# A change to a kernel

A Trainium2 kernel in Tile for eight cores. Each change is traced through the code before it is run; then its result is given, and at the end why.

## The inputs

From the reference program:

~~~python
kernel_name = 'mk_cond_seq_d2_seqx_r2_c563f6'
~~~

The reference program's inputs, by name, type and shape, before any split over the cores:

~~~text
x: bfloat16 [8, 512, 512]
cond_2048: bfloat16 [8, 1024]
mask_BxSx1_fk1: bfloat16 [8, 512, 1]
mask_BxS_ff1: bfloat16 [8, 512]
L0_cond_ln_w: bfloat16 [512]
L0_cond_ln_b: bfloat16 [512]
L0_cond_Wq: bfloat16 [512, 512]
L0_cond_bq: bfloat16 [512]
L0_cond_Wk: bfloat16 [512, 512]
L0_cond_bk: bfloat16 [512]
L0_cond_Wv: bfloat16 [512, 512]
L0_cond_bv: bfloat16 [512]
L0_cond_W_emb: bfloat16 [1024, 1024]
L0_cond_b_emb: bfloat16 [1024]
L0_cond_ln2_w: bfloat16 [512]
L0_cond_ln2_b: bfloat16 [512]
L0_cond_W_out: bfloat16 [512, 512]
L0_cond_b_out: bfloat16 [512]
L1_cond_norm_w: bfloat16 [512]
L1_cond_norm_b: bfloat16 [512]
L1_cond_q_w: bfloat16 [512, 512]
L1_cond_q_b: bfloat16 [512]
L1_cond_k_w: bfloat16 [512, 512]
L1_cond_k_b: bfloat16 [512]
L1_cond_v_w: bfloat16 [512, 512]
L1_cond_v_b: bfloat16 [512]
L1_cond_emb_w: bfloat16 [1024, 1024]
L1_cond_emb_b: bfloat16 [1024]
L1_cond_sb_norm_w: bfloat16 [512]
L1_cond_sb_norm_b: bfloat16 [512]
L1_cond_out_w: bfloat16 [512, 512]
L1_cond_out_b: bfloat16 [512]
~~~

## The kernel

This version passes the check below. Parts that the changes do not touch are left out, as marked.

~~~python
from concourse import bass, mybir
from concourse.libnrt import PhysicalAddress, get_dma_mask_from_physical, logical_to_physical_core_id
BF = mybir.dt.bfloat16
F32 = mybir.dt.float32
ALU = mybir.AluOpType
ACTF = mybir.ActivationFunctionType
AX = mybir.AxisListType
P = 128
T = 512
D = 512
NT = 4
EPS = 1e-5
def input_shard_spec():
    b = ("core_a", "core_b", "hbm")
    return {
        "x": (b, None, None),
        "cond_2048": (b, None),
        "mask_BxSx1_fk1": (b, None, None),
        "mask_BxS_ff1": (b, None),
    }
SAFE_LO, SAFE_HI = 1e-30, 1e30
SAFE_SCORE2 = 3600.0
def kernel(tc, ins, outs):
    nc = tc.nc
    out = outs[0]
    V, S, G, PE = nc.vector, nc.scalar, nc.gpsimd, nc.tensor
    branch_engines = [mybir.EngineType.PE, mybir.EngineType.DVE, mybir.EngineType.Activation]
    import contextlib
    with contextlib.ExitStack() as ctx:
        cst = ctx.enter_context(tc.sbuf_pool(name="cst", bufs=1))
# ... lines 31 to 34 left out
        psA = ctx.enter_context(tc.psum_pool(name="psA", bufs=2))
        psB = ctx.enter_context(tc.psum_pool(name="psB", bufs=4))
        def bank(dt=F32):
            if dt == F32:
                return psB.tile([P, 512], F32, name="bk", tag="bk")
            return psB.tile([P, 1024], BF, name="bkh", tag="bk")
        x_sb = act.tile([P, NT, D], BF, name="x_sb")
# ... lines 42 to 58 left out
        rowsA = cst.tile([16, P], BF, name="rowsA")
        rowsB = cst.tile([64, P], BF, name="rowsB")
        NA = load_rows(rowsA, ["L0_cond_ln_w", "L0_cond_ln_b", "mask_BxSx1_fk1", "L0_cond_bq"], nc.scalar, 0)
        def load_w(name, eng, pieces=2):
            w = wp.tile([P, 4, D], BF, name="w_" + name)
            src = ins[name].rearrange("(c p) d -> p c d", p=P)
            step = 4 // pieces
            for i in range(pieces):
                eng.dma_start(out=w[:, i * step:(i + 1) * step, :], in_=src[:, i * step:(i + 1) * step, :])
            return w
        def load_bc(ap, name, eng):
            t_ = cst.tile([P, D], BF, name=name)
            eng.dma_start(out=t_[:], in_=ap.to_broadcast([P, D]))
            return t_
# ... lines 73 to 77 left out
        bo0 = load_bc(ins["L0_cond_b_out"].rearrange("(o d) -> o d", o=1), "bo0", nc.sync)
        m1bc = load_bc(ins["mask_BxS_ff1"][:, :], "m1bc", nc.sync)
        bv1 = load_bc(ins["L1_cond_v_b"].rearrange("(o d) -> o d", o=1), "bv1", nc.sync)
        NB = load_rows(rowsB, ["mask_BxS_ff1", "cond_2048", "L0_cond_ln2_w", "L0_cond_ln2_b", "L0_cond_b_emb",
                               "L1_cond_norm_w", "L1_cond_norm_b", "L1_cond_q_b", "L1_cond_k_b",
                               "L1_cond_sb_norm_w", "L1_cond_sb_norm_b", "L1_cond_emb_b"], nc.sync, NA)
        def load_emb(name, eng):
            w = wp.tile([P, 8, 2 * D], BF, name="we_" + name, tag="we")
            src = ins[name].rearrange("(c p) d -> p c d", p=P)
            for i in range(4):
                eng.dma_start(out=w[:, 2 * i:2 * i + 2, :], in_=src[:, 2 * i:2 * i + 2, :])
            return w
        we0 = load_emb("L0_cond_W_emb", nc.sync)
        wo0 = load_w("L0_cond_W_out", nc.sync, 1)
        bq0r = cst.tile([1, D], BF, name="bq0r")
# ... lines 93 to 103 left out
        warm = cst.tile([P, D], BF, name="warm")
        V.memset(warm[:], 0.0)
        mhalf = cst.tile([P, NT], F32, name="mhalf")
        V.memset(mhalf[:], -0.5)
        ones1 = cst.tile([1, P], BF, name="ones1")
        V.memset(ones1[:], 1.0)
        onesc = cst.tile([P, 1], BF, name="onesc")
        V.memset(onesc[:], 1.0)
        mean = cst.tile([P, P], BF, name="mean")
        V.memset(mean[:], 1.0 / P)
        tiny = cst.tile([P, 1], F32, name="tiny")
        S.activation(out=tiny[:], in_=mhalf[:, 0:1], func=ACTF.Exp)
        ident = cst.tile([P, P], BF, name="ident")
# ... lines 117 to 119 left out
        pair = cst.tile([P, 2], BF, name="pair")
# ... lines 121 to 123 left out
        heads = cst.tile([P, 4], BF, name="heads")
# ... lines 125 to 127 left out
        att_bd = cst.tile([P, 4, P], BF, name="att_bd")
        V.memset(att_bd[:], 0.0)
        qM = act.tile([P, 4, 4, T], BF, name="qM")
        V.memset(qM[:, 0, :, :], 0.0)
        def keep_busy(n):
            wps = bank()
            for i in range(n):
                PE.matmul(wps[:], lhsT=warm[:, :P], rhs=warm[:], start=True, stop=True)
        keep_busy(15)
        colA = cst.tile([P, NA], F32, name="colA")
        colB = cst.tile([P, NB], F32, name="colB")
        def columns(rows, n, col):
            colp = bank(BF)
            PE.transpose(colp[:, :n], rows[:n, :], ident[:n, :n])
            S.activation(out=col[:], in_=colp[:, :n], func=ACTF.Copy)
        def cvs(name):
            a, r = where[name]
            return colA[:, a:a + r] if a < NA else colB[:, a - NA:a - NA + r]
        def cv(name, c):
            return cvs(name)[:, c:c + 1]
        class Norm:
            def __init__(self, src, z, tag, zsrc=None, chunks=1):
                self.src, self.z, self.tag, self.chunks = src, z, tag, chunks
                self.zsrc = src if zsrc is None else zsrc
                self.mv = rot.tile([P, 2], F32, name="mv", tag="mv" + tag)
                self.st = rot.tile([P, chunks, 6], F32, name="stt", tag="stt" + tag)
                self.rs = rot.tile([P, 1], F32, name="rs", tag="rs" + tag)
            def moments(self):
                for k in range(self.chunks):
                    self.chunk(k)
            def chunk(self, k):
                w = D // self.chunks
                V.bn_stats(out=self.st[:, k, :], in_=self.src[:, k * w:(k + 1) * w])
            def gathered(self):
                V.bn_aggr(out=self.mv[:], in_=self.st[:])
            def rstd(self):
                V.tensor_scalar(out=self.mv[:, 1:2], in0=self.mv[:, 1:2], scalar1=EPS, scalar2=None, op0=ALU.add)
                G.tensor_tensor(out=self.rs[:], in0=self.mv[:, 1:2], in1=mhalf[:, 0:1], op=ALU.pow)
            def apply(self):
                V.tensor_scalar(out=self.z, in0=self.zsrc, scalar1=self.mv[:, 0:1], scalar2=self.rs[:], op0=ALU.subtract, op1=ALU.mult)
        def stats(*norms):
            for f in (Norm.moments, Norm.gathered, Norm.rstd):
                for n_ in norms:
                    f(n_)
        def turned(z, tiles):
            wd = P * len(tiles)
            tps = []
            for c2 in range(2):
                tp = bank(BF)
                for ci in range(2):
                    c = 2 * c2 + ci
                    for i, t in enumerate(tiles):
                        PE.transpose(tp[:, ci * wd + i * P: ci * wd + (i + 1) * P], z[:, t, c * P:(c + 1) * P], ident[:])
                tps.append(tp)
            return tps
        def transposed(z, w, b, dst, tiles, only_act=False):
            wd = P * len(tiles)
            n0 = tiles[0] * P
            tps = turned(z, tiles)
            for c in (0, 2, 1, 3):
                src = tps[c // 2][:, (c % 2) * wd:(c % 2 + 1) * wd]
                d = dst[:, c, n0:n0 + wd]
                if c < 2 and not only_act:
                    V.tensor_scalar(out=d, in0=src, scalar1=w(c), scalar2=b(c), op0=ALU.mult, op1=ALU.add)
                else:
                    S.activation(out=d, in_=src, func=ACTF.Identity, scale=w(c), bias=b(c))
        def mask_weight(mbc, name, tag):
            mm = cst.tile([P, 1], F32, name="mm" + tag)
            V.tensor_reduce(out=mm[:], in_=mbc[:], axis=AX.X, op=ALU.max)
            em = cst.tile([P, NT], F32, name="em" + tag)
            V.tensor_scalar(out=em[:], in0=cvs(name), scalar1=mm[:], scalar2=1e6, op0=ALU.subtract, op1=ALU.mult)
            emb = cst.tile([P, NT], BF, name="embb" + tag)
            S.activation(out=emb[:], in_=em[:], func=ACTF.Exp)
            emv = cst.tile([P, NT], F32, name="emv" + tag)
            V.tensor_tensor(out=emv[:], in0=emb[:], in1=cvs(name), op=ALU.mult)
            return mm, emb, emv
        def value_bias(bv, emv, tag):
            bvm = act.tile([P, NT, D], BF, name="bvm" + tag, tag="bvm" + tag)
            for t in range(NT):
                G.tensor_tensor(out=bvm[:, t, :], in0=bv[:], in1=emv[:, t:t + 1].to_broadcast([P, D]), op=ALU.mult)
            return bvm
        def all_true(good, n, total, tag):
            rows = good.shape[0]
            fp = bank()
            PE.matmul(fp[0:1, :n], lhsT=onesc[:rows, :], rhs=good, start=True, stop=True)
            cnt = cst.tile([1, 1], F32, name="cnt" + tag)
            V.tensor_reduce(out=cnt[:], in_=fp[0:1, :n], axis=AX.X, op=ALU.add)
            flag = cst.tile([1, 1], mybir.dt.int32, name="flag" + tag)
            V.tensor_scalar(out=flag[:], in0=cnt[:], scalar1=total - 0.5, scalar2=None, op0=ALU.is_lt)
            return flag
        def unsafe(flag, label, engines=branch_engines):
            return tc.If(nc.values_load(flag[0:1, 0:1], engines=engines, min_val=0, max_val=1), label=label)
        def with_bias(src, bo, tag):
            xb = act.tile([P, NT, D], F32, name="xb" + tag, tag="xb")
            for t in range(NT):
                G.tensor_tensor(out=xb[:, t, :], in0=src[:, t, :], in1=bo[:], op=ALU.add)
            return xb
        z0 = act.tile([P, NT, D], BF, name="z0", tag="z")
        xnT = act.tile([P, 4, T], BF, name="xnT", tag="xnT")
        ek = act.tile([P, NT, D], BF, name="ek", tag="e1")
        vv = act.tile([P, NT, D], BF, name="vv", tag="e3")
        eqT = act.tile([P, 4, T], BF, name="eqT", tag="e2")
        sums = cst.tile([P, 36], F32, name="sums")
        rec = cst.tile([P, 36], F32, name="rec")
        y0 = act.tile([P, NT, D], BF, name="y0", tag="e4")
        lnw, lnb = (lambda c: cv("L0_cond_ln_w", c)), (lambda c: cv("L0_cond_ln_b", c))
        def key(t):
            kp = bank()
            for c in range(4):
                PE.matmul(kp[:], lhsT=xnT[:, c, t * P:(t + 1) * P], rhs=wk0[:, c, :], start=(c == 0), stop=(c == 3))
            S.activation(out=ek[:, t, :], in_=kp[:], func=ACTF.Exp)
        def query(j):
            qp = bank()
            for c in range(4):
                PE.matmul(qp[:], lhsT=wq0[:, c, j * P:(j + 1) * P], rhs=xnT[:, c, :], start=(c == 0), stop=(c == 3))
            S.activation(out=eqT[:, j, :], in_=qp[:], func=ACTF.Exp, bias=cv("L0_cond_bq", j))
        def value0(t):
            vp = bank()
            for c in range(4):
                PE.matmul(vp[:], lhsT=xnT[:, c, t * P:(t + 1) * P], rhs=wv0[:, c, :], start=(c == 0), stop=(c == 3))
            V.scalar_tensor_tensor(out=vv[:, t, :], in0=vp[:], scalar=emv0[:, t:t + 1], in1=bvm0[:, t, :], op0=ALU.mult, op1=ALU.add)
# ... lines 249 to 254 left out
        n0[1].rstd()
        n0[2].moments()
        n0[0].apply()
        n0[1].apply()
        n0[3].moments()
        n0[2].gathered()
        n0[3].gathered()
# ... lines 262 to 265 left out
        n0[2].apply()
        n0[3].apply()
        keep_busy(1)
        key(0)
        mm0, em0, emv0 = mask_weight(m0bc, "mask_BxSx1_fk1", "0")
        bvm0 = value_bias(bv0, emv0, "0")
        transposed(z0, lnw, lnb, xnT, [2, 3])
        key(1)
        key(2)
        key(3)
        for j in (1, 2):
            G.memset(qM[:, j, :, :], 0.0)
        value0(0)
        V.memset(qM[:, 3, :, :], 0.0)
        value0(1)
        sp = bank()
        for j in range(4):
            for t in range(NT):
                PE.matmul(sp[:, j:j + 1], lhsT=ek[:, t, j * P:(j + 1) * P], rhs=em0[:, t:t + 1], start=(t == 0), stop=(t == 3))
        V.tensor_copy(out=sums[:, 0:4], in_=sp[:, 0:4])
        V.reciprocal(out=rec[:, 0:4], in_=sums[:, 0:4])
        value0(2)
        value0(3)
        query(0)
        columns(rowsB, NB, colB)
        query(1)
        def mix_k():
            ap_ = bank()
            for j in range(4):
                for t in range(NT):
                    PE.matmul(ap_[:, j * P:(j + 1) * P], lhsT=ek[:, t, j * P:(j + 1) * P], rhs=vv[:, t, j * P:(j + 1) * P],
                              start=(t == 0), stop=(t == 3))
            ap3 = ap_[:].rearrange("p (j l) -> p j l", j=4)
            for hh in range(2):
                sl = slice(64 * hh, 64 * hh + 64)
                V.tensor_tensor(out=att_bd[sl, :, sl], in0=ap3[sl, :, sl],
                                in1=rec[sl, 0:4].unsqueeze(2).to_broadcast([64, 4, 64]), op=ALU.mult)
        def mixed(t):
            yp = bank()
            for j in range(4):
                PE.matmul(yp[:, j * P:(j + 1) * P], lhsT=eqT[:, j, t * P:(t + 1) * P], rhs=att_bd[:, j, :], start=True, stop=True)
            V.tensor_tensor(out=y0[:, t, :].rearrange("p (h d) -> p h d", h=8), in0=yp[:].rearrange("p (h d) -> p h d", h=8),
                            in1=rec[:, 4 + 8 * t:12 + 8 * t].unsqueeze(2).to_broadcast([P, 8, 64]), op=ALU.mult)
        mix_k()
        mm1, em1, emv1 = mask_weight(m1bc, "mask_BxS_ff1", "1")
        bvm1 = value_bias(bv1, emv1, "1")
        query(2)
        sig = cst.tile([P, 8], F32, name="sig")
        S.activation(out=sig[:], in_=cvs("cond_2048"), func=ACTF.Tanh, scale=0.5)
        V.tensor_scalar(out=sig[:], in0=sig[:], scalar1=1.0, scalar2=0.5, op0=ALU.add, op1=ALU.mult)
        silb = cst.tile([P, 8], BF, name="silb")
        V.tensor_tensor(out=silb[:], in0=sig[:], in1=cvs("cond_2048"), op=ALU.mult)
        query(3)
        va = act.tile([P, NT, 16, 33], BF, name="va")
        for t in range(NT):
            G.tensor_copy(out=va[:, t, :, 32:33], in_=em1[:, t:t + 1].unsqueeze(2).to_broadcast([P, 16, 1]))
        keep_busy(2)
        sq_ = bank()
        for j in range(4):
            for t in range(NT):
                o = t * 8 + 2 * j
                PE.matmul(sq_[:, o:o + 2], lhsT=eqT[:, j, t * P:(t + 1) * P], rhs=pair[:], start=True, stop=True)
        V.tensor_copy(out=sums[:, 4:36], in_=sq_[:, 0:32])
        good = cst.tile([P, 36], BF, name="good")
        low = cst.tile([P, 36], BF, name="low")
        V.reciprocal(out=rec[:, 4:36], in_=sums[:, 4:36])
        V.tensor_scalar(out=low[:], in0=sums[:], scalar1=SAFE_LO, scalar2=None, op0=ALU.is_gt)
        mixed(0)
        V.scalar_tensor_tensor(out=good[:], in0=sums[:], scalar=SAFE_HI, in1=low[:], op0=ALU.is_lt, op1=ALU.mult)
        flag0 = all_true(good[:], 36, 36.0 * P, "0")
        mixed(1)
        with unsafe(flag0, "l0"):
            mb = fbk.tile([1, T], F32, name="mb", tag="f_s")
            V.tensor_scalar(out=mb[:], in0=m0bc[0:1, :], scalar1=mm0[0:1, :], scalar2=1e6, op0=ALU.subtract, op1=ALU.mult)
            mbhi = fbk.tile([1, T], BF, name="mbhi", tag="f_p")
            V.tensor_copy(out=mbhi[:], in_=mb[:])
            mblo = fbk.tile([1, T], BF, name="mblo", tag="f_lo")
            V.tensor_tensor(out=mblo[:], in0=mb[:], in1=mbhi[:], op=ALU.subtract)
            fmax = fbk.tile([P, 8], F32, name="fmax", tag="f_max")
            for j in range(4):
                kp = bank()
                for c in range(4):
                    PE.matmul(kp[:], lhsT=wk0[:, c, j * P:(j + 1) * P], rhs=xnT[:, c, :], start=(c == 0), stop=False)
                PE.matmul(kp[:], lhsT=ones1[:], rhs=mbhi[:], start=False, stop=False)
                PE.matmul(kp[:], lhsT=ones1[:], rhs=mblo[:], start=False, stop=True)
                V.tensor_reduce(out=fmax[:, j:j + 1], in_=kp[:], axis=AX.X, op=ALU.max, negate=True)
                fe = fbk.tile([P, T], BF, name="fe", tag="f_e")
                S.activation(out=fe[:], in_=kp[:], func=ACTF.Exp, bias=fmax[:, j:j + 1], accum_out=sums[:, j:j + 1])
                tp = bank(BF)
                for t in range(NT):
                    PE.transpose(tp[:, t * P:(t + 1) * P], fe[:, t * P:(t + 1) * P], ident[:])
                V.tensor_copy(out=ek[:, :, j * P:(j + 1) * P], in_=tp[:, :512].rearrange("p (t d) -> p t d", t=4))
            for t in range(NT):
# ... lines 359 to 363 left out
                fm = fbk.tile([P, 8], F32, name="fm", tag="f_max")
                V.tensor_reduce(out=fm[:], in_=q3, axis=AX.X, op=ALU.max)
                fq = fbk.tile([P, D], F32, name="fq", tag="f_q")
                V.tensor_tensor(out=fq[:].rearrange("p (h d) -> p h d", h=8), in0=q3,
                                in1=fm[:].unsqueeze(2).to_broadcast([P, 8, 64]), op=ALU.subtract)
                fe = fbk.tile([P, D], BF, name="feq", tag="f_e")
# ... lines 370 to 384 left out
        def conditioning(we, be, lw, lb, tag):
            ep = bank()
            for j in range(8):
                for c in range(8):
                    PE.matmul(ep[:, j:j + 1], lhsT=we[:, c, j * P:(j + 1) * P], rhs=silb[:, c:c + 1], start=(c == 0), stop=(c == 7))
            e = cst.tile([P, 8], F32, name="e" + tag)
            V.tensor_tensor(out=e[:], in0=ep[:, :8], in1=cvs(be), op=ALU.add)
            A = cst.tile([P, 4], F32, name="A" + tag)
            B = cst.tile([P, 4], F32, name="B" + tag)
            V.scalar_tensor_tensor(out=A[:], in0=e[:, 0:4], scalar=1.0, in1=cvs(lw), op0=ALU.add, op1=ALU.mult)
            V.scalar_tensor_tensor(out=B[:], in0=e[:, 0:4], scalar=1.0, in1=cvs(lb), op0=ALU.add, op1=ALU.mult)
            V.tensor_tensor(out=B[:], in0=B[:], in1=e[:, 4:8], op=ALU.add)
            return A, B
        class Stylize:
            def __init__(self, y, z, tiles, A, B, wo, res, dst, tag, halves=False):
                self.__dict__.update(y=y, z=z, tiles=tiles, A=A, B=B, wo=wo, res=res, dst=dst, tag=tag, halves=halves)
                self.w = len(tiles) * P
            def stats(self):
                self.nm = [Norm(self.y[:, t, :], self.z[:, t, :], self.tag + str(i)) for i, t in enumerate(self.tiles)]
                stats(*self.nm)
            def apply(self):
                for n_ in self.nm:
                    n_.apply()
            def turn(self):
                w, A, B = self.w, self.A, self.B
                self.sT = rot.tile([P, 4, w], BF, name="sT", tag="sT")
                tps = turned(self.z, self.tiles)
                tp = [tps[c // 2][:, (c % 2) * w:(c % 2 + 1) * w] for c in range(4)]
                if not self.halves:
                    for c in range(4):
                        S.activation(out=self.sT[:, c, :], in_=tp[c], func=ACTF.Silu, scale=A[:, c:c + 1], bias=B[:, c:c + 1])
                    return
                self.u = rot.tile([P, 4, w], BF, name="u", tag="u")
                for c in range(4):
                    V.tensor_scalar(out=self.u[:, c, :], in0=tp[c], scalar1=A[:, c:c + 1], scalar2=B[:, c:c + 1], op0=ALU.mult, op1=ALU.add)
            def gate(self):
                th = rot.tile([P, 4, self.w], BF, name="th", tag="th")
                S.activation(out=th[:], in_=self.u[:], func=ACTF.Tanh)
                V.scalar_tensor_tensor(out=self.sT[:], in0=th[:], scalar=1.0, in1=self.u[:], op0=ALU.add, op1=ALU.mult)
            def project(self, i):
                t = self.tiles[i]
                op = bank()
                for c in range(4):
                    PE.matmul(op[:], lhsT=self.sT[:, c, i * P:(i + 1) * P], rhs=self.wo[:, c, :], start=(c == 0), stop=(c == 3))
                V.tensor_tensor(out=self.dst(t), in0=op[:], in1=self.res(t), op=ALU.add)
            def begin(self, out, i, res, bo, cols):
                PE.matmul(out, lhsT=mean[:], rhs=bo[:, cols], start=True, stop=False)
                PE.matmul(out, lhsT=ident[:], rhs=res[:, self.tiles[i], cols], start=False, stop=False)
            def finish(self, out, i, cols):
                for c in range(4):
                    PE.matmul(out, lhsT=self.sT[:, c, i * P:(i + 1) * P], rhs=self.wo[:, c, cols], start=False, stop=(c == 3))
        def value(t):
            vp = bank()
            for c in range(4):
                PE.matmul(vp[:], lhsT=xnT1[:, c, t * P:(t + 1) * P], rhs=wv1[:, c, :], start=(c == 0), stop=(c == 3))
            V.scalar_tensor_tensor(out=va[:, t, :, 0:32], in0=vp[:].rearrange("p (h d) -> p h d", h=16), scalar=emv1[:, t:t + 1],
                                   in1=bvm1[:, t, :].rearrange("p (h d) -> p h d", h=16), op0=ALU.mult, op1=ALU.add)
        nrm = cst.tile([P, 2], BF, name="nrm")
        sqq = act.tile([P, 4, T], BF, name="sqq", tag="e1")
        sqk = act.tile([P, 4, T], BF, name="sqk", tag="e3")
        def project_q(j):
            pp = bank()
            for c in range(4):
                PE.matmul(pp[:], lhsT=wq1[:, c, j * P:(j + 1) * P], rhs=xnT1[:, c, :], start=(c == 0), stop=(c == 3))
            q = rot.tile([P, T], BF, name="q", tag="q")
            V.tensor_scalar(out=q[:], in0=pp[:], scalar1=cv("L1_cond_q_b", j), scalar2=None, op0=ALU.add)
            for h in range(4):
                r = slice(32 * h, 32 * h + 32)
                if j == 0 and h % 2 == 1:
                    S.activation(out=qM[r, j, h, :], in_=q[r, :], func=ACTF.Copy)
                else:
                    V.tensor_copy(out=qM[r, j, h, :], in_=q[r, :])
            G.tensor_tensor(out=sqq[:, j, :], in0=q[:], in1=q[:], op=ALU.mult)
        def project_k(j):
            pp = bank()
            for c in range(4):
                PE.matmul(pp[:], lhsT=wk1[:, c, j * P:(j + 1) * P], rhs=xnT1[:, c, :], start=(c == 0), stop=(c == 3))
            if j == 0:
                S.activation(out=kT[:, j, :], in_=pp[:], func=ACTF.Identity, bias=cv("L1_cond_k_b", j))
            else:
                V.tensor_scalar(out=kT[:, j, :], in0=pp[:], scalar1=cv("L1_cond_k_b", j), scalar2=None, op0=ALU.add)
            G.tensor_tensor(out=sqk[:, j, :], in0=kT[:, j, :], in1=kT[:, j, :], op=ALU.mult)
        def norms(i):
            np_ = bank()
            for j in range(4):
                for t in range(NT):
                    o = 16 * j + 4 * t
                    PE.matmul(np_[:, o:o + 4], lhsT=(sqq, sqk)[i][:, j, t * P:(t + 1) * P], rhs=heads[:], start=True, stop=True)
            V.tensor_reduce(out=nrm[:, i:i + 1], in_=np_[:, :64], axis=AX.X, op=ALU.max)
        def bound_rows():
            bp = bank()
            for i in range(2):
                PE.matmul(bp[0:1, i * P:(i + 1) * P], lhsT=nrm[:, i:i + 1], rhs=ident[:], start=True, stop=True)
            nm = cst.tile([1, 2], F32, name="nm")
            V.tensor_reduce(out=nm[:], in_=bp[0:1, :2 * P].rearrange("o (i p) -> o i p", i=2), axis=AX.X, op=ALU.max)
            bnd = cst.tile([1, 1], F32, name="bnd")
            V.tensor_tensor(out=bnd[:], in0=nm[:, 0:1], in1=nm[:, 1:2], op=ALU.mult)
            ok = cst.tile([1, 1], F32, name="ok")
            V.tensor_scalar(out=ok[:], in0=bnd[:], scalar1=SAFE_SCORE2, scalar2=None, op0=ALU.is_lt)
            flag = cst.tile([1, 1], mybir.dt.int32, name="flag1")
            V.tensor_scalar(out=flag[:], in0=ok[:], scalar1=0.5, scalar2=None, op0=ALU.is_lt)
            return flag
        x1 = act.tile([P, NT, D], BF, name="x1")
        z1 = act.tile([P, NT, D], BF, name="z1", tag="z")
        z2 = act.tile([P, NT, D], BF, name="z2", tag="z2")
        xnT1 = act.tile([P, 4, T], BF, name="xnT1", tag="xnT")
        kT = act.tile([P, 4, T], BF, name="kT", tag="e2")
        S.activation(out=tiny[:], in_=rec[:, 0:1], func=ACTF.Silu)
        n1 = [Norm(y0[:, t, :], z1[:, t, :], "b%d" % t) for t in range(NT)]
        sa = Stylize(y0, z1, [0, 1], None, None, wo0, None, None, "b")
        sb = Stylize(y0, z1, [2, 3], None, None, wo0, None, None, "b")
        opa = psA.tile([P, 1024], F32, name="opa", tag="st")
        opb = psA.tile([P, 1024], F32, name="opb", tag="st")
        full = slice(0, D)
        halves = [slice(0, 512), slice(512, 1024)]
        n2 = [Norm((opa, opb)[t // 2][:, halves[t % 2]], z2[:, t, :], "c%d" % t, zsrc=x1[:, t, :]) for t in range(NT)]
        stats(n1[0], n1[1])
        mixed(2)
        n1[0].apply()
        mixed(3)
        n1[1].apply()
        A0, B0 = conditioning(we0, "L0_cond_b_emb", "L0_cond_ln2_w", "L0_cond_ln2_b", "0")
        sa.A = sb.A = A0
        sa.B = sb.B = B0
        for i in range(2):
            sa.begin(opa[:, halves[i]], i, x_sb, bo0, full)
        sa.turn()
        stats(n1[2], n1[3])
        keep_busy(4)
        n1[2].apply()
        n1[3].apply()
        for i in range(2):
            sa.finish(opa[:, halves[i]], i, full)
        for i in range(2):
            sb.begin(opb[:, halves[i]], i, x_sb, bo0, full)
        sb.turn()
        stats(n2[0], n2[1])
        keep_busy(4)
        for t in (0, 1):
            S.activation(out=x1[:, t, :], in_=n2[t].src, func=ACTF.Copy)
        n2[0].apply()
        n2[1].apply()
        sb.finish(opb[:, halves[0]], 0, full)
        sb.finish(opb[:, halves[1]], 1, full)
        stats(n2[2], n2[3])
        for t in (2, 3):
            S.activation(out=x1[:, t, :], in_=n2[t].src, func=ACTF.Copy)
        S.activation(out=tiny[:], in_=sb.sT[:, 3, 0:1], func=ACTF.Exp)
        lnw1, lnb1 = (lambda c: cv("L1_cond_norm_w", c)), (lambda c: cv("L1_cond_norm_b", c))
        transposed(z2, lnw1, lnb1, xnT1, [0, 1], True)
        n2[2].apply()
        n2[3].apply()
        A1, B1 = conditioning(we1, "L1_cond_emb_b", "L1_cond_sb_norm_w", "L1_cond_sb_norm_b", "1")
        value(0)
        value(1)
        transposed(z2, lnw1, lnb1, xnT1, [2, 3])
        Ah1 = cst.tile([P, 4], F32, name="Ah1")
        Bh1 = cst.tile([P, 4], F32, name="Bh1")
        V.tensor_scalar(out=Ah1[:], in0=A1[:], scalar1=0.5, scalar2=None, op0=ALU.mult)
        V.tensor_scalar(out=Bh1[:], in0=B1[:], scalar1=0.5, scalar2=None, op0=ALU.mult)
        xb1 = with_bias(x1, bo1, "1")
        ctx1.close()
        y1 = act.tile([P, NT, D], BF, name="y1")
        z3 = act.tile([P, NT, D], BF, name="z3", tag="z")
        o_sb = act.tile([P, NT, D], BF, name="o_sb", tag="e4")
        recv = act.tile([P, 7, NT, D], BF, name="recv")
        def attention_true_max(tiles):
            mb = fbk.tile([P, T], F32, name="mb1", tag="f_q")
            V.tensor_scalar(out=mb[:], in0=m1bc[:], scalar1=mm1[:], scalar2=1e6, op0=ALU.subtract, op1=ALU.mult)
            fv = act.tile([P, NT, D], BF, name="fv", tag="e1")
            for t in range(NT):
                vp = bank()
                for c in range(4):
                    PE.matmul(vp[:], lhsT=xnT1[:, c, t * P:(t + 1) * P], rhs=wv1[:, c, :], start=(c == 0), stop=(c == 3))
                V.tensor_tensor(out=fv[:, t, :], in0=vp[:], in1=bv1[:], op=ALU.add)
                V.tensor_scalar(out=fv[:, t, :], in0=fv[:, t, :], scalar1=cv("mask_BxS_ff1", t), scalar2=None, op0=ALU.mult)
            with tc.For_i(0, 4, 1) as g:
                kg = kT[:, bass.ds(g, 1), :].rearrange("p o n -> p (o n)")
                for h in range(4):
                    qg = qM[:, bass.ds(g, 1), h, :].rearrange("p o n -> p (o n)")
                    for t in tiles:
                        sp_ = bank()
                        PE.matmul(sp_[:], lhsT=qg[:, t * P:(t + 1) * P], rhs=kg, start=True, stop=True)
                        fs = fbk.tile([P, T], F32, name="fs", tag="f_s")
                        V.tensor_tensor(out=fs[:], in0=sp_[:], in1=mb[:], op=ALU.add)
                        fm = fbk.tile([P, 2], F32, name="fm1", tag="f_max")
                        V.tensor_reduce(out=fm[:, 0:1], in_=fs[:], axis=AX.X, op=ALU.max, negate=True)
                        fe = fbk.tile([P, T], BF, name="fe1", tag="f_e")
                        S.activation(out=fe[:], in_=fs[:], func=ACTF.Exp, bias=fm[:, 0:1], accum_out=fm[:, 1:2])
                        tp = bank(BF)
                        for m in range(NT):
                            PE.transpose(tp[:, m * P:(m + 1) * P], fe[:, m * P:(m + 1) * P], ident[:])
                        fp = fbk.tile([P, T], BF, name="fp1", tag="f_p")
                        V.tensor_copy(out=fp[:], in_=tp[:, :512])
                        yp = bank()
                        for m in range(NT):
                            fvg = fv[:, m, :].rearrange("p (g h d) -> p g h d", g=4, h=4)[:, bass.ds(g, 1), h, :].rearrange("p o d -> p (o d)")
                            PE.matmul(yp[:, 0:32], lhsT=fp[:, m * P:(m + 1) * P], rhs=fvg, start=(m == 0), stop=(m == 3))
                        V.reciprocal(out=fm[:, 0:1], in_=fm[:, 1:2])
                        yg = y1[:, t, :].rearrange("p (g h d) -> p g h d", g=4, h=4)[:, bass.ds(g, 1), h, :].rearrange("p o d -> p (o d)")
                        V.tensor_scalar(out=yg, in0=yp[:, 0:32], scalar1=fm[:, 0:1], scalar2=None, op0=ALU.mult)
        od = out.rearrange("b (t p) d -> p b t d", p=P)
        blocks = [[0, 1], [2], [3]]
        last = len(blocks) - 1
        nlast = Norm(y1[:, 3, :], z3[:, 3, :], "e", chunks=4)
        class Group:
            def __init__(self, bi, g):
                self.bi, self.g, self.tiles = bi, g, blocks[bi]
                self.n = len(self.tiles)
                self.pt = None
            def alloc(self):
                if self.pt is None:
                    self.pt = rot.tile([P, 4, 4, self.n * P], BF, name="pt", tag="pt")
            def values(self, h):
                if h == 0:
                    self.yp = psB.tile([P, self.n, 4, 33], F32, name="yp", tag="bk")
                for i in range(self.n):
                    for m in range(4):
                        mm = PE.matmul(self.yp[:, i, h, :], lhsT=self.pt[:, m, h, i * P:(i + 1) * P], rhs=va[:, m, self.g * 4 + h, :],
                                  start=(m == 0), stop=(m == 3))
                if h == 3:
                    self.normalize()
            def normalize(self):
                    rc = rot.tile([P, self.n, 4, 1], F32, name="rc", tag="rc")
                    V.reciprocal(out=rc[:], in_=self.yp[:, :, :, 32:33])
                    for i, t in enumerate(self.tiles):
                        V.tensor_tensor(out=y1[:, t, self.g * P:(self.g + 1) * P].rearrange("p (h d) -> p h d", h=4), in0=self.yp[:, i, :, 0:32],
                                        in1=rc[:, i, :, :].to_broadcast([P, 4, 32]), op=ALU.mult)
                    if self.bi == last:
                        nlast.chunk(self.g)
        class Step:
            def __init__(self, grp, k):
                self.grp, self.k = grp, k
            def scores(self):
                g, n = self.grp.g, self.grp.n
                n0, w = self.grp.tiles[0] * P, n * P
                self.st = psA.tile([P, 1024], F32, name="st", tag="st")
                hs = 512 // w
                for q in range(2):
                    if n == 2:
                        m, h0 = self.k, 2 * q
                    else:
                        m, h0 = 2 * self.k + q, 0
                    PE.matmul(self.st[:, 512 * q:512 * q + 512].rearrange("p (h n) -> p h n", h=hs), lhsT=kT[:, g, m * P:(m + 1) * P],
                              rhs=qM[:, g, h0:h0 + hs, n0:n0 + w], start=True, stop=True)
            def exp(self):
                self.grp.alloc()
                ms = 2 // self.grp.n
                S.activation(out=self.grp.pt[:, self.k * ms:(self.k + 1) * ms, :, :].rearrange("p m h n -> p (m h n)"), in_=self.st[:], func=ACTF.Exp)
        groups = [[Group(bi, g) for g in range(4)] for bi in range(len(blocks))]
        steps, done_at = [], {}
        for gs in groups:
            for grp in gs:
                for k in range(2 * grp.n):
                    steps.append(Step(grp, k))
                done_at[(grp.bi, grp.g)] = len(steps) - 1
        NS = len(steps)
        fill = {k: [] for k in range(NS + 8)}
        flag1 = []
        def at(k, f, *args):
            fill[k].append((f, args))
        def values_all(grp):
            for h in range(4):
                grp.values(h)
        def branch(bi):
            with unsafe(flag1[0], "l1_%d" % bi, mybir.ALL_ENGINES):
                attention_true_max(blocks[bi])
                if bi == last:
                    nlast.moments()
        sty = [Stylize(y1, z3, tiles, A1 if bi == last else Ah1, B1 if bi == last else Bh1, wo1,
                       lambda t: xb1[:, t, :], lambda t: o_sb[:, t, :], "d%d" % bi, halves=bi < last)
               for bi, tiles in enumerate(blocks)]
        with tc.collective(replica_groups=[list(range(8))], shared_outs=[recv[:]], sems=len(blocks) + 1) as cc:
            def gather(bi):
                tiles = blocks[bi]
                sl = slice(tiles[0], tiles[-1] + 1)
                split = bi == last
                def slot(mask):
                    return bi + 1 if split and mask != 0xffff else bi
                for arm in tc.SwitchCoreId([mybir.EngineType.Pool, mybir.EngineType.SP]):
                    rank = arm.logical % 8
                    root = logical_to_physical_core_id(arm.logical - rank, arm.node_id_4, trn_type="TRN2")
                    if rank == 0:
                        masks = {r: get_dma_mask_from_physical(
                            logical_to_physical_core_id(arm.logical + r, arm.node_id_4, trn_type="TRN2"), root) for r in range(1, 8)}
                        if bi == 0:
                            cc.wait_entry_barrier(synchronizes=[recv[:]])
                        nc.sync.dma_start(out=od[:, 0, sl, :], in_=o_sb[:, sl, :])
                        for k in (bi, bi + 1):
# ... lines 674 to 677 left out
                            for r in ranks:
                                if runs and runs[-1][1] == r:
                                    runs[-1][1] = r + 1
                                else:
                                    runs.append([r, r + 1])
                            cc.wait_inc(cc.sems[k], sum(bin(masks[r]).count("1") for r in ranks),
                                        acquire=[recv[:, a - 1:b - 1, sl, :] for a, b in runs])
                            for a, b in runs:
                                for t in tiles:
                                    nc.sync.dma_start(out=od[:, a:b, t, :], in_=recv[:, a - 1:b - 1, t, :])
                    else:
                        pa = PhysicalAddress.from_phys(root)
                        mask = get_dma_mask_from_physical(arm.pa.phys, root)
                        cc.remote_dma(recv[:, rank - 1, sl, :], o_sb[:, sl, :], remote_sem=cc.sems[slot(mask)], pid=pa.pnc,
                                      routing_id=pa.rid, dma_engine_mask=mask)
            at(0, project_q, 1)
            at(1, project_k, 1)
            at(3, project_q, 2)
            at(4, project_k, 2)
            at(7, project_q, 3)
            at(8, project_k, 3)
            at(11, norms, 0)
            at(12, norms, 1)
            at(14, lambda: flag1.append(bound_rows()))
            for gs in groups:
                for grp in gs:
                    k = done_at[(grp.bi, grp.g)]
                    if grp.n == 2 and grp.g < 3:
                        for h in range(4):
                            at(k + h, grp.values, h)
                    else:
                        for h in range(4):
                            at(k + h // 2, grp.values, h)
            for bi in range(last):
                k = done_at[(bi, 3)] + 2
                fill[k][:0] = [(branch, (bi,)), (sty[bi].stats, ())]
                at(k + 1, sty[bi].apply)
                at(k + 2, sty[bi].turn)
                at(k + 4, sty[bi].gate)
                for i in range(len(blocks[bi])):
                    at(k + 5 + i, sty[bi].project, i)
                at(k + 5 + len(blocks[bi]) - 1, gather, bi)
            with tc.manual_schedule(engines={mybir.EngineType.PE, mybir.EngineType.Activation, mybir.EngineType.DVE}):
                project_k(0)
                project_q(0)
                value(2)
                steps[0].scores()
                steps[1].scores()
                value(3)
                for k in range(NS):
                    steps[k].exp()
                    if k + 2 < NS:
                        steps[k + 2].scores()
                    for f, args in fill[k]:
                        f(*args)
                for k in range(NS, NS + 8):
                    for f, args in fill[k]:
                        f(*args)
                opl = psA.tile([P, 1024], F32, name="opl", tag="st")
                ops = [opl[:, 0:512], opl[:, 512:1024]]
                cols = [slice(0, 256), slice(256, 512)]
                for k in range(2):
                    sty[last].begin(ops[k][:, :256], 0, x1, bo1, cols[k])
                keep_busy(7)
                branch(last)
                S.activation(out=tiny[:], in_=groups[last][3].pt[:, 3, 3, 0:1], func=ACTF.Silu)
                nlast.gathered()
                nlast.rstd()
                nlast.apply()
                sty[last].turn()
                for k in range(2):
                    sty[last].finish(ops[k][:, :256], 0, cols[k])
                V.tensor_copy(out=o_sb[:, 3, cols[0]], in_=ops[0][:, :256])
                S.activation(out=o_sb[:, 3, cols[1]], in_=ops[1][:, :256], func=ACTF.Copy)
                gather(last)
~~~

## The check

Each version is built for the chip and then run in the instruction-level simulator with its race detector on. The run must end, and the outputs must be finite and agree with the reference within bounds. A version can fail by a data race, a semaphore race, a deadlock, NaN or inf, wrong values, a read of memory that it has not written, or a refusal by the build. The simulator fills memory that was never written with NaN and refuses most reads of bytes that still belong to an earlier tile. Tile gives a tile its slot at its first write; tiles of one tag take their slots in the order in which the code first writes them, while other ready work may be reordered; a deadlock over slots is found when the kernel is built.

## Change 1, to the kernel above

~~~diff
--- before.py
+++ after.py
@@ -171,14 +171,11 @@
                     f(n_)
         def turned(z, tiles):
             wd = P * len(tiles)
-            tps = []
-            for c2 in range(2):
-                tp = bank(BF)
-                for ci in range(2):
-                    c = 2 * c2 + ci
-                    for i, t in enumerate(tiles):
-                        PE.transpose(tp[:, ci * wd + i * P: ci * wd + (i + 1) * P], z[:, t, c * P:(c + 1) * P], ident[:])
-                tps.append(tp)
+            tps = [bank(BF), bank(BF)]
+            for i, t in enumerate(tiles):
+                for c in range(4):
+                    o = (c % 2) * wd + i * P
+                    PE.transpose(tps[c // 2][:, o:o + P], z[:, t, c * P:(c + 1) * P], ident[:])
             return tps
         def transposed(z, w, b, dst, tiles, only_act=False):
             wd = P * len(tiles)
@@ -269,6 +266,7 @@
         key(0)
         mm0, em0, emv0 = mask_weight(m0bc, "mask_BxSx1_fk1", "0")
         bvm0 = value_bias(bv0, emv0, "0")
+        V.memset(qM[:, 3, :, :], 0.0)
         transposed(z0, lnw, lnb, xnT, [2, 3])
         key(1)
         key(2)
@@ -276,7 +274,6 @@
         for j in (1, 2):
             G.memset(qM[:, j, :, :], 0.0)
         value0(0)
-        V.memset(qM[:, 3, :, :], 0.0)
         value0(1)
         sp = bank()
         for j in range(4):
@@ -288,6 +285,13 @@
         value0(3)
         query(0)
         columns(rowsB, NB, colB)
+        mm1, em1, emv1 = mask_weight(m1bc, "mask_BxS_ff1", "1")
+        bvm1 = value_bias(bv1, emv1, "1")
+        sig = cst.tile([P, 8], F32, name="sig")
+        S.activation(out=sig[:], in_=cvs("cond_2048"), func=ACTF.Tanh, scale=0.5)
+        V.tensor_scalar(out=sig[:], in0=sig[:], scalar1=1.0, scalar2=0.5, op0=ALU.add, op1=ALU.mult)
+        silb = cst.tile([P, 8], BF, name="silb")
+        V.tensor_tensor(out=silb[:], in0=sig[:], in1=cvs("cond_2048"), op=ALU.mult)
         query(1)
         def mix_k():
             ap_ = bank()
@@ -307,14 +311,7 @@
             V.tensor_tensor(out=y0[:, t, :].rearrange("p (h d) -> p h d", h=8), in0=yp[:].rearrange("p (h d) -> p h d", h=8),
                             in1=rec[:, 4 + 8 * t:12 + 8 * t].unsqueeze(2).to_broadcast([P, 8, 64]), op=ALU.mult)
         mix_k()
-        mm1, em1, emv1 = mask_weight(m1bc, "mask_BxS_ff1", "1")
-        bvm1 = value_bias(bv1, emv1, "1")
         query(2)
-        sig = cst.tile([P, 8], F32, name="sig")
-        S.activation(out=sig[:], in_=cvs("cond_2048"), func=ACTF.Tanh, scale=0.5)
-        V.tensor_scalar(out=sig[:], in0=sig[:], scalar1=1.0, scalar2=0.5, op0=ALU.add, op1=ALU.mult)
-        silb = cst.tile([P, 8], BF, name="silb")
-        V.tensor_tensor(out=silb[:], in0=sig[:], in1=cvs("cond_2048"), op=ALU.mult)
         query(3)
         va = act.tile([P, NT, 16, 33], BF, name="va")
         for t in range(NT):
@@ -330,10 +327,10 @@
         low = cst.tile([P, 36], BF, name="low")
         V.reciprocal(out=rec[:, 4:36], in_=sums[:, 4:36])
         V.tensor_scalar(out=low[:], in0=sums[:], scalar1=SAFE_LO, scalar2=None, op0=ALU.is_gt)
+        V.scalar_tensor_tensor(out=good[:], in0=sums[:], scalar=SAFE_HI, in1=low[:], op0=ALU.is_lt, op1=ALU.mult)
         mixed(0)
-        V.scalar_tensor_tensor(out=good[:], in0=sums[:], scalar=SAFE_HI, in1=low[:], op0=ALU.is_lt, op1=ALU.mult)
+        mixed(1)
         flag0 = all_true(good[:], 36, 36.0 * P, "0")
-        mixed(1)
         with unsafe(flag0, "l0"):
             mb = fbk.tile([1, T], F32, name="mb", tag="f_s")
             V.tensor_scalar(out=mb[:], in0=m0bc[0:1, :], scalar1=mm0[0:1, :], scalar2=1e6, op0=ALU.subtract, op1=ALU.mult)
@@ -421,12 +418,14 @@
                 th = rot.tile([P, 4, self.w], BF, name="th", tag="th")
                 S.activation(out=th[:], in_=self.u[:], func=ACTF.Tanh)
                 V.scalar_tensor_tensor(out=self.sT[:], in0=th[:], scalar=1.0, in1=self.u[:], op0=ALU.add, op1=ALU.mult)
-            def project(self, i):
+            def project(self, i, half):
                 t = self.tiles[i]
-                op = bank()
-                for c in range(4):
-                    PE.matmul(op[:], lhsT=self.sT[:, c, i * P:(i + 1) * P], rhs=self.wo[:, c, :], start=(c == 0), stop=(c == 3))
-                V.tensor_tensor(out=self.dst(t), in0=op[:], in1=self.res(t), op=ALU.add)
+                if half == 0:
+                    self.op = bank()
+                for c in (2 * half, 2 * half + 1):
+                    PE.matmul(self.op[:], lhsT=self.sT[:, c, i * P:(i + 1) * P], rhs=self.wo[:, c, :], start=(c == 0), stop=(c == 3))
+                if half == 1:
+                    V.tensor_tensor(out=self.dst(t), in0=self.op[:], in1=self.res(t), op=ALU.add)
             def begin(self, out, i, res, bo, cols):
                 PE.matmul(out, lhsT=mean[:], rhs=bo[:, cols], start=True, stop=False)
                 PE.matmul(out, lhsT=ident[:], rhs=res[:, self.tiles[i], cols], start=False, stop=False)
@@ -459,7 +458,7 @@
             pp = bank()
             for c in range(4):
                 PE.matmul(pp[:], lhsT=wk1[:, c, j * P:(j + 1) * P], rhs=xnT1[:, c, :], start=(c == 0), stop=(c == 3))
-            if j == 0:
+            if j < 3:
                 S.activation(out=kT[:, j, :], in_=pp[:], func=ACTF.Identity, bias=cv("L1_cond_k_b", j))
             else:
                 V.tensor_scalar(out=kT[:, j, :], in0=pp[:], scalar1=cv("L1_cond_k_b", j), scalar2=None, op0=ALU.add)
@@ -506,35 +505,36 @@
         A0, B0 = conditioning(we0, "L0_cond_b_emb", "L0_cond_ln2_w", "L0_cond_ln2_b", "0")
         sa.A = sb.A = A0
         sa.B = sb.B = B0
+        keep_busy(2)
+        sa.turn()
+        stats(n1[2], n1[3])
         for i in range(2):
             sa.begin(opa[:, halves[i]], i, x_sb, bo0, full)
-        sa.turn()
-        stats(n1[2], n1[3])
-        keep_busy(4)
+        for i in range(2):
+            sb.begin(opb[:, halves[i]], i, x_sb, bo0, full)
         n1[2].apply()
         n1[3].apply()
-        for i in range(2):
-            sa.finish(opa[:, halves[i]], i, full)
-        for i in range(2):
-            sb.begin(opb[:, halves[i]], i, x_sb, bo0, full)
+        sa.finish(opa[:, halves[0]], 0, full)
         sb.turn()
+        sa.finish(opa[:, halves[1]], 1, full)
         stats(n2[0], n2[1])
-        keep_busy(4)
         for t in (0, 1):
             S.activation(out=x1[:, t, :], in_=n2[t].src, func=ACTF.Copy)
         n2[0].apply()
         n2[1].apply()
+        keep_busy(3)
         sb.finish(opb[:, halves[0]], 0, full)
+        stats(n2[2])
+        S.activation(out=x1[:, 2, :], in_=n2[2].src, func=ACTF.Copy)
         sb.finish(opb[:, halves[1]], 1, full)
-        stats(n2[2], n2[3])
-        for t in (2, 3):
-            S.activation(out=x1[:, t, :], in_=n2[t].src, func=ACTF.Copy)
-        S.activation(out=tiny[:], in_=sb.sT[:, 3, 0:1], func=ACTF.Exp)
+        stats(n2[3])
+        S.activation(out=x1[:, 3, :], in_=n2[3].src, func=ACTF.Copy)
         lnw1, lnb1 = (lambda c: cv("L1_cond_norm_w", c)), (lambda c: cv("L1_cond_norm_b", c))
-        transposed(z2, lnw1, lnb1, xnT1, [0, 1], True)
         n2[2].apply()
+        transposed(z2, lnw1, lnb1, xnT1, [0, 1])
         n2[3].apply()
         A1, B1 = conditioning(we1, "L1_cond_emb_b", "L1_cond_sb_norm_w", "L1_cond_sb_norm_b", "1")
+        S.activation(out=tiny[:], in_=xnT1[:, 3, 0:1], func=ACTF.Exp)
         value(0)
         value(1)
         transposed(z2, lnw1, lnb1, xnT1, [2, 3])
@@ -602,7 +602,7 @@
                     for m in range(4):
                         mm = PE.matmul(self.yp[:, i, h, :], lhsT=self.pt[:, m, h, i * P:(i + 1) * P], rhs=va[:, m, self.g * 4 + h, :],
                                   start=(m == 0), stop=(m == 3))
-                if h == 3:
+                if h == 3 and (self.bi, self.g) != (last, 3):
                     self.normalize()
             def normalize(self):
                     rc = rot.tile([P, self.n, 4, 1], F32, name="rc", tag="rc")
@@ -650,7 +650,11 @@
             with unsafe(flag1[0], "l1_%d" % bi, mybir.ALL_ENGINES):
                 attention_true_max(blocks[bi])
                 if bi == last:
-                    nlast.moments()
+                    for k in range(3):
+                        nlast.chunk(k)
+                    gl = groups[last][3]
+                    V.tensor_copy(out=gl.yp[:, 0, :, 0:32], in_=y1[:, 3, 3 * P:4 * P].rearrange("p (h d) -> p h d", h=4))
+                    V.memset(gl.yp[:, 0, :, 32:33], 1.0)
         sty = [Stylize(y1, z3, tiles, A1 if bi == last else Ah1, B1 if bi == last else Bh1, wo1,
                        lambda t: xb1[:, t, :], lambda t: o_sb[:, t, :], "d%d" % bi, halves=bi < last)
                for bi, tiles in enumerate(blocks)]
@@ -690,12 +694,11 @@
                         mask = get_dma_mask_from_physical(arm.pa.phys, root)
                         cc.remote_dma(recv[:, rank - 1, sl, :], o_sb[:, sl, :], remote_sem=cc.sems[slot(mask)], pid=pa.pnc,
                                       routing_id=pa.rid, dma_engine_mask=mask)
-            at(0, project_q, 1)
-            at(1, project_k, 1)
-            at(3, project_q, 2)
-            at(4, project_k, 2)
-            at(7, project_q, 3)
-            at(8, project_k, 3)
+            at(0, project_k, 1)
+            at(2, project_q, 2)
+            at(3, project_k, 2)
+            at(6, project_q, 3)
+            at(7, project_k, 3)
             at(11, norms, 0)
             at(12, norms, 1)
             at(14, lambda: flag1.append(bound_rows()))
@@ -712,11 +715,13 @@
                 k = done_at[(bi, 3)] + 2
                 fill[k][:0] = [(branch, (bi,)), (sty[bi].stats, ())]
                 at(k + 1, sty[bi].apply)
-                at(k + 2, sty[bi].turn)
-                at(k + 4, sty[bi].gate)
+                d = len(blocks[bi]) - 1
+                at(k + 2 + d, sty[bi].turn)
+                at(k + 4 + d, sty[bi].gate)
                 for i in range(len(blocks[bi])):
-                    at(k + 5 + i, sty[bi].project, i)
-                at(k + 5 + len(blocks[bi]) - 1, gather, bi)
+                    at(k + 5 + d + 2 * i, sty[bi].project, i, 0)
+                    at(k + 6 + d + 2 * i, sty[bi].project, i, 1)
+                at(k + 6 + 3 * d, gather, bi)
             with tc.manual_schedule(engines={mybir.EngineType.PE, mybir.EngineType.Activation, mybir.EngineType.DVE}):
                 project_k(0)
                 project_q(0)
@@ -724,6 +729,7 @@
                 steps[0].scores()
                 steps[1].scores()
                 value(3)
+                project_q(1)
                 for k in range(NS):
                     steps[k].exp()
                     if k + 2 < NS:
@@ -738,12 +744,13 @@
                 cols = [slice(0, 256), slice(256, 512)]
                 for k in range(2):
                     sty[last].begin(ops[k][:, :256], 0, x1, bo1, cols[k])
-                keep_busy(7)
                 branch(last)
+                groups[last][3].normalize()
                 S.activation(out=tiny[:], in_=groups[last][3].pt[:, 3, 3, 0:1], func=ACTF.Silu)
                 nlast.gathered()
                 nlast.rstd()
                 nlast.apply()
+                keep_busy(9)
                 sty[last].turn()
                 for k in range(2):
                     sty[last].finish(ops[k][:, :256], 0, cols[k])
~~~

### Trace

1. The hunks, in order.
   - `turned`: both `bk` banks are taken at once, with tiles as the outer loop.
   - `V.memset(qM[:, 3...])` moves ahead of a `transposed`.
   - Mask 1, `bvm1`, `sig` and `silb` move ahead of `query(1)`.
   - `good` precedes `mixed(0)`, and `mixed(1)` precedes `all_true`.
   - `project` becomes two halves holding `self.op`.
   - `kT` for j<3 is written by ScalarE.
   - Layer 0's tail is reordered over `opa`, `opb`, `sT` and `x1`; the `tiny` Exp reads `xnT1`.
   - Group (last,3) normalizes after the branch, and the branch writes `gl.yp` in PSUM.
   - `project_q(1)` moves ahead of the loop, other projections come one step earlier, and turn/gate/project/gather come later.
   - `keep_busy` counts change.

2. Does `turned` still fill the same places? For two tiles wd=256. At i=0, c=0 writes columns 0:128 of bank 0 and c=1 writes 256:384; c=2 and c=3 do the same in bank 1. At i=1, c=3 writes 384:512 of bank 1. The consumer reads `tps[c // 2][:, (c % 2) * wd:...]`, so the layout agrees. For one tile, o is 0 or 128. Transposes overwrite and never accumulate two-byte data, and the runs are 128 long and aligned. All places are filled before any consumer is issued.

3. Do the moved layer-1 inputs exist in time? `columns(rowsB, NB, colB)` stands immediately before `mask_weight(m1bc, ...)`, and `cvs` returns `colB` views. `m1bc` and `bv1` are loaded far above. `silb` is still written before both `conditioning` calls, and `em1` before the `va` copies. `qM[:,3]` is cleared long before `project_q(3)`. Nothing is read early.

4. `good` needs `low` and `sums`, both written above it. `flag0` still precedes `unsafe(flag0, "l0")`, and `mixed(1)` still precedes that branch, so a fallback rewrite of `y0` comes after both. Part of the branch body (lines 370 to 384) is not printed, but its position after `mixed(0)` and `mixed(1)` is unchanged.

5. Layer 0's tail: can `begin` and `finish` disturb each other? `opa` and `opb` are [128,1024] fp32, 4096 bytes, two banks each. With two buffers that is four banks, beside the four of psB, eight in all. Each half is one 2 KiB bank with its own `start=True`. The Trainium skill's PSUM page states that a first matmul clears bits only in its own bank and written quadrants, so opening all four groups before the finishes is harmless. `stats(n2[2])` reads `opb` half 0 while `sb.finish(opb[:, halves[1]], ...)` writes half 1, a different bank.

6. Does `sb.turn()` between `sa.finish` 0 and 1 lock the `sT` slot? The buffer count of `rot` is left out. With one slot, the activation writing sb's `sT` waits for `sa.finish(opa[:, halves[1]], 1, full)`. That finish needs `sa.sT`, `wo0` and `opa`, nothing of sb's. sb's transposes need only psB banks and `z1`, and occupy two of four. The finish is TensorE's and the activation ScalarE's, so the finish can go on while the activation waits. There is no cycle under either count.

7. `x1[:,2,:]` is copied from `n2[2].src` before `n2[2].apply()` reads it as `zsrc`; the same holds for tile 3. `transposed(z2,...,[0,1])` follows the applies of 0 and 1. It writes `xnT1[:,3,0:256]`, so the `tiny` read at `[:,3,0:1]` is of written data.

8. Are scores ever ahead of their projections? In block 0 each group has four steps, and step k issues `steps[k + 2].scores()`. Group 1 starts at step 4, scored at k=2; `project_q(1)` precedes the loop and `project_k(1)` is at 0. Group 2 starts at 8, scored at k=6; projections are at 2 and 3. Group 3 starts at 12, scored at k=10; projections are at 6 and 7. `norms` at 11 and 12 follow all of them, and `flag1` is filled at 14, before its first use at 17.

9. Does the late schedule stay in range and ordered? Done steps are 15 for block 0; 17, 19, 21, 23 for block 1; 25, 27, 29, 31 for block 2; NS=32 and `fill` reaches 39.
   - bi=0: k=17, d=1. Apply 18, turn 20, gate 22, halves of tile 0 at 23 and 24, halves of tile 1 at 25 and 26, gather 26, appended after the project.
   - bi=1: k=25, d=0. Apply 26, turn 27, gate 29, halves at 30 and 31, gather 31.

   `branch(1)` is prepended at 25, between two finished projects: tile 0's second half is at 24 and tile 1's first is appended after the branch. No open `op` crosses it. The output slices are complete at each gather; part of `gather` is left out, but its three-call order is unchanged.

10. Can four `bk` slots run out with `op` held over a step?
    - At 23, yp(1,3) and op are live: two. At 24 both end.
    - At 25, yp(2,0) and op again.
    - At 27, yp(2,1) and two turn banks make three.
    - At 31, yp(2,3) and op make two.
    - At 32 only yp(2,3) remains.

    For block 0, yp lives up to four steps beside one projection bank. `op` has four matmuls: half 0 covers c=0,1 with start on c=0, half 1 covers c=2,3 with stop on c=3. Values run in other banks between, so the sum survives.

11. The held `gl.yp` across `branch(last)`: does the fallback still fit? Inside the loop `sp_`, `tp` and `yp` are each consumed within an iteration, so three live tiles at most fit the three remaining slots. `opl`, opened by `begin`, lies in psA and the fallback uses only psB. `keep_busy(9)` and the two turn banks come after `normalize()` has consumed `gl.yp`.

12. Is the branch's write legal and equivalent? VectorE copies bf16 `y1[:, 3, 384:512]` as [P,4,32] to fp32 PSUM, a four-byte write the Trainium skill's PSUM page permits. `memset` puts 1.0 in column 32 of each head. `normalize()` then computes reciprocal 1, rewrites the same `y1`, and runs `nlast.chunk(3)`; chunks 0 to 2 are redone in the branch. If the branch is skipped, `gl.yp` holds the matmul results with all four heads finished at 32. All four chunks exist before `nlast.gathered()` either way. `gl.yp` is allocated at 31, before the branch is traced.

13. ScalarE's Identity with a bias reads fp32 PSUM and writes bf16 SBUF, as the j=0 arm did. GpSimd's square reads `kT` from SBUF, not PSUM. The `keep_busy` results are never read.

14. No fault is found. The riskiest access is the PSUM tile kept across the last branch and overwritten there; it is closed by `groups[last][3].normalize()` directly after `branch(last)`, with three free banks meanwhile. Residual doubt is over the unprinted pool sizes and the builder's handling of a tile live across the loop. The forecast is a pass.

Verdict before the run: it passes the check (chance of passing: 86 in 100).

### Result

The version deadlocked.

~~~text
concourse.bass_interp.DeadlockException: Deadlock detected!
Tile bk_3588 (needed by I-3576, BassTileLoopBlock from kernel.py::561) is waiting for a slot of tag 'bk' (without tag= or offset=, a tile's tag is its name) of pool 'psB' (bufs=4); only 1 of that tag's slots is held (by yp_2864), but this control-flow block can't start until as many are free as its body uses.
If the tiles on a line above must be live at the same time, raise bufs= for their tag or give some of them another tag.
Core 0, ins I-3676, InstBNStats from kernel.py::160 deadlocked waiting for instruction I-3609, InstTensorScalarPtr from kernel.py::585 to complete in instruction I-3676
Core 0, ins I-3676, InstBNStats from kernel.py::160 deadlocked waiting for instruction I-3675, InstTensorScalarPtr from kernel.py::585 to complete in instruction I-3676
Core 0, ins I-3676, InstBNStats from kernel.py::160 deadlocked waiting for instruction I-3576, BassTileLoopBlock from kernel.py::561 to start in instruction I-3676
Core 0, ins I-3677, InstBNStats from kernels/tile_own_0c4
~~~

## Trying a fix

The message says that the loop block at line 561, `tc.For_i` in `attention_true_max`, cannot start: tag `bk` of `psB` has four slots, `yp_2864` holds one, and the block waits for as many free slots as its body uses. The body takes `sp_`, `tp` and `yp` afresh over twelve or more passes of its unrolled code, so step 11's count of three live tiles is not the count that matters; the block evidently wants all four. The condition `(self.bi, self.g) != (last, 3)` leaves the last `yp` unread until `normalize()` after `branch(last)`, behind the loop. The last printed line is cut. A repair must hold that tile outside `bk`. All eight PSUM banks are allotted, but tag `st` of `psA` has a spare slot once the score steps end: one for this `yp`, one for `opl`. Branches at 17 and 25 have no open `yp` or `op`.

~~~diff
--- before.py
+++ after.py
@@ -598,5 +598,8 @@
             def values(self, h):
                 if h == 0:
-                    self.yp = psB.tile([P, self.n, 4, 33], F32, name="yp", tag="bk")
+                    if (self.bi, self.g) == (last, 3):
+                        self.yp = psA.tile([P, self.n, 4, 33], F32, name="ypl", tag="st")
+                    else:
+                        self.yp = psB.tile([P, self.n, 4, 33], F32, name="yp", tag="bk")
                 for i in range(self.n):
                     for m in range(4):
~~~

With the last `yp` in tag `st`, all four `bk` slots are free when the last loop starts. Its first write comes at step 31, after all scores, so it takes the slot that step 30's exp released; `opl` takes step 31's. Both then stay live, exactly two tiles in two slots, and the branch takes no `st` tile. PSUM totals stay at eight banks. The remaining risk is a fault in the reordered tail that the deadlock hid. Chance of passing: 88 in 100.

The patched version passed the check.

The pass confirms that moving the last `yp` off `bk` cures the fault: the loop finds four free slots, and the late `normalize()` stays. It does not show a run on a chip. The cause's "twelve or more passes" is false for this branch: `blocks[last]` is `[3]`, so the body has four passes, taking twelve `bk` tiles. "A repair must hold that tile outside `bk`" is too strong as well: normalizing before the branch, as the code before the change did, also frees its slot, but gives up the late `normalize()`. Given up is the spare `st` slot: `opl` and the held tile fill both.

## Why change 1 failed

The rule comes from the message: here the loop block starts only once as many slots of tag `bk` are free as its body uses, which is all four, however briefly each tile lives. The release of the held tile needs the reads in `normalize()`, which come after the branch that contains the loop, and this closes the cycle. Before the change, `if h == 3:` normalized at once, so no `bk` tile with readers after the branch crossed the loop.

On a chip. The build stops while the instructions are being ordered, so no program exists and nothing reaches a chip.

The trace in hindsight. Step 11 went wrong: "three live tiles at most fit the three remaining slots". It counted simultaneous liveness inside one iteration and assumed that the loop takes slots one by one as its tiles need them.

The printed code showed a `bk` tile with a reader after the branch, held across a `For_i` whose unrolled heads call `bank()` many times, against `bufs=4`. Step 14 named exactly this tile as the riskiest access, then closed it with "three free banks meanwhile", the same count.

Step 10 is right that at 32 "only yp(2,3) remains", and step 9 is right that no open `op` crosses `branch(1)`.

To carry over. When a change keeps a pool tile live across an `If` or `For_i`, check whether the block's body takes new tiles of that tag: where these are the only tiles of the tag that it uses, as in this loop, the block needs all the slots its body uses free at its start, so in-iteration liveness can be too small a count.
